# A change to a kernel

A Trainium2 kernel in raw Bass. Each change is traced through the code before it is run; then its result is given, and at the end why.

## The inputs

From the reference program:

~~~python
kernel_name = 'mk_adaln_d1_jaxref_r4_f7cf9a'
~~~

The reference program's inputs, by name, type and shape:

~~~text
L0_attn_x: float32 [4, 1024, 512]
L0_attn_ln1_g: float32 [512]
L0_attn_ln1_b: float32 [512]
L0_attn_ln2_g: float32 [512]
L0_attn_ln2_b: float32 [512]
L0_attn_tm_w: float32 [512]
L0_attn_tm_u: float32 [512]
L0_attn_tm_mu_r: float32 [512]
L0_attn_tm_mu_k: float32 [512]
L0_attn_tm_mu_v: float32 [512]
L0_attn_tm_Wr: float32 [512, 512]
L0_attn_tm_Wk: float32 [512, 512]
L0_attn_tm_Wv: float32 [512, 512]
L0_attn_tm_Wout: float32 [512, 512]
L0_attn_cm_mu_r: float32 [512]
L0_attn_cm_mu_k: float32 [512]
L0_attn_cm_Wr: float32 [512, 512]
L0_attn_cm_Wk: float32 [512, 512]
L0_attn_cm_Wv: float32 [512, 512]
L0_ffn_Wr: float32 [8, 512]
L0_ffn_Wg: float32 [8, 352, 512]
L0_ffn_Wu: float32 [8, 352, 512]
L0_ffn_Wd: float32 [8, 512, 352]
L0_ffn_Wsg: float32 [704, 512]
L0_ffn_Wsu: float32 [704, 512]
L0_ffn_Wsd: float32 [512, 704]
L0_c: float32 [4, 512]
L0_wmod: float32 [512, 3072]
~~~

## The kernel

This version passes the check below. Parts that the changes do not touch are left out, as marked.

~~~python
import math
from contextlib import ExitStack
import concourse.bass as bass
from concourse import mybir
ALU = mybir.AluOpType
ACT = mybir.ActivationFunctionType
AX = mybir.AxisListType
F32 = mybir.dt.float32
F32R = mybir.dt.float32r
I32 = mybir.dt.int32
P = 128
D = 512
C = D // P
B, T = 4, 1024
N = B * T
NT = N // P
TPB = T // P
EPS = 1e-5
E = 8
# ... lines 20 to 27 left out
NJ = NPAIR + NSINGLE
FU = 15
SPLIT = 19
# ... lines 31 to 36 left out
XS_ROWS = E * REGION + SPARE
GROUPS = [(0, 8), (8, 8), (16, 8), (24, 4), (28, 4)]
GT = max(size for _, size in GROUPS)
# ... lines 40 to 46 left out
        self.sem = sem
        self.at = {name: i + 1 for i, name in enumerate(names)}
    def done(self, n, name):
        return self.sem, n * len(self.at) + self.at[name]
# ... lines 51 to 53 left out
    def done(self, n, name):
        return self.sem_of[name], n + 1
class Tile:
    def __init__(self, pair, offset, count, first=0):
        self.pair, self.offset, self.count, self.first = pair, offset, count, first
# ... lines 59 to 75 left out
assert sum(is_single(j) for j in range(NJ)) == NSINGLE and not is_single(NJ - 1)
EARLY0 = 2 * FU
ROUTED0 = 2 * SPLIT
# ... lines 79 to 168 left out
    done = -lead
# ... lines 170 to 173 left out
        done = max(done, CHANNEL_UP_TO[n])
# ... lines 175 to 212 left out
def build(nc, io, out):
# ... lines 214 to 217 left out
    mod_d = scratch("mod_rows", [B, 6 * D])
# ... lines 219 to 223 left out
    xs_d = scratch("expert_in_rows", [XS_ROWS, D])
    ys_d = scratch("expert_out_rows", [NU * P, D])
    ctx = ExitStack()
    with ctx:
        def sem(name):
            return ctx.enter_context(nc.semaphore(name))
        def pair_of_sems(name):
            return [sem(f"{name}{p}") for p in range(2)]
        def steps(name, *names):
            return Steps(sem(name), *names)
        def flat(ap):
            return ap.rearrange("p a b -> p (a b)")
# ... lines 236 to 243 left out
        row_of_tile = tables.put("row_of_tile", [P, NJ], I32)
# ... lines 245 to 257 left out
        single_from = after_vecs.put("single_from", [P, 1, E])
# ... lines 259 to 277 left out
        first = w1_shelf
# ... lines 279 to 312 left out
        second = Shelf(nc, w1_at)
# ... lines 314 to 332 left out
        second.at = max(second.at, w1_at + 8 * 4 * C * D + 4 * (2 * D + D + 8 * D))
# ... lines 334 to 354 left out
        assert second.at <= route_at
        routing = Shelf(nc, route_at)
        slots = routing.put("slots", [P, 2, NT], I32)
        w1 = routing.put("w1", [P, NT, 1])
        w2 = routing.put("w2", [P, NT, 1])
        route = {name: routing.put("route_" + name, [P, GT, E]) for name in ("iota", "ex", "sc", "oh1", "oh2")}
        slot_f = Shelf(nc, routing.at - 2 * 4 * GT * E).put("slot_f", [P, 2 * NT, 1])
        out_slots = Shelf(nc, routing.at - 4 * GT * E).put("out_slots", [P, 2, NT], I32)
        assert GT * E == 2 * NT
# ... lines 364 to 367 left out
        region = routing.put("region", [P, 1, E])
# ... lines 369 to 371 left out
        assert routing.at <= kept_at
# ... lines 373 to 377 left out
        assert made.at <= sc_at + 4 * 2 * D
# ... lines 379 to 386 left out
        mod3 = third.put("mod3", [P, B, D])
        y_rows = third.put("y_rows", [P, 2, D])
        assert third.at <= w1_at
# ... lines 390 to 392 left out
        assert fourth.at <= route_at
        temp = Shelf(nc, w2_at + 4 * RAW)
        count = {name: temp.put("count_" + name, [P, 1, E]) for name in ("total", "padded", "even", "paired", "single", "pair_end", "single_end")}
# ... lines 396 to 404 left out
        row_f = temp.put("row_f", [P, NJ, 1])
        assert temp.at <= w2_at + 4 * (2 * RAW - D)
# ... lines 407 to 419 left out
        mod_t_in = pair_of_sems("mod_t_in")
        gb_in = sem("gb_in")
        x_in = pair_of_sems("x_in")
        h_out = pair_of_sems("h_out")
        hin_in = pair_of_sems("hin_in")
        x2_out = pair_of_sems("x2_out")
        x2_in = pair_of_sems("x2_in")
        x2r_in = pair_of_sems("x2r_in")
        xr_in = pair_of_sems("xr_in")
        xres_out = pair_of_sems("xres_out")
        h3_out = pair_of_sems("h3_out")
# ... lines 431 to 434 left out
        rs_out = sem("rs_out")
        fb_in = pair_of_sems("fb_in")
# ... lines 437 to 450 stand in the diff
        y1_in = pair_of_sems("y1_in")
        y2_in = pair_of_sems("y2_in")
        final_out = pair_of_sems("final_out")
# ... lines 454 to 490 left out
        tk_pe = steps("tk_pe", "turned", "cv")
# ... lines 492 to 508 left out
        pads_zero = sem("pads_zero")
        dn_pad = sem("dn_pad")
        raw_pad = sem("raw_pad")
        hid_pad = sem("hid_pad")
        route_vec = sem("route_vec")
        route_exp = sem("route_exp")
        route_pe = sem("route_pe")
        route_done = sem("route_done")
# ... lines 517 to 560 left out
        def mod_t_ready(t):
            batch = t.n // TPB
# ... lines 563 to 565 left out
                eng.wait_ge(h_out[p], 16 * (NT // 2))
        MOD_AT = [1, 2, 7, 8, 9, 14]
        MOD_DONE = MOD_AT[-1]
# ... lines 569 to 574 stand in the diff
        def load_raw_gu(sp, i, gu_rows):
            sp.dma_start(raw[i][:, 0:C * GU], gu_rows).then_inc(raw_gu_in[i], 16)
        def load_raw_dn(sp, i, dn_rows):
# ... lines 578 to 582 left out
        def wait_a2(eng):
            eng.wait_ge(*lg_vec.done(NT - 1, "copied"))
            for p in range(2):
                eng.wait_ge(xres_out[p], 16 * (NT // 2))
                eng.wait_ge(h3_out[p], 16 * (NT // 2))
# ... lines 588 to 593 left out
        def _(sp):
# ... lines 595 to 604 left out
            def store_mod(m):
                sp.wait_ge(mod_vec, MOD_AT[m])
                sp.dma_start(mod_d[:, m * D:(m + 1) * D], mod_rows[m]).then_inc(mod_out, 16)
# ... lines 608 to 620 left out
            for b in range(B):
                sp.dma_start(flat(mod1[:, b]), mod_d[b, 0:2 * D].partition_broadcast(P)).then_inc(mod1_in, 16)
# ... lines 623 to 628 left out
            sp.dma_start(u_bc[:], io["u"].partition_broadcast(P)).then_inc(u_in, 16)
# ... lines 630 to 635 left out
            def load_x(t):
                if t.pair is None and t.n < 3:
                    return
                row = sp.snap(t.n * P) if t.pair is not None else t.n * P
                if t.back(2).real():
                    sp.wait_ge(*lnh_vec.done(t.back(2).n, "scaled"))
                sp.dma_start(x_t[:, t.p, :], x_d[bass.ds(row, P), :]).then_inc(x_in[t.p], 16)
            def store_h(t):
                row = sp.snap(t.n * P) if t.pair is not None else t.n * P
                sp.wait_ge(*lnh_vec.done(t.n, "h"))
                sp.dma_start(h_d[bass.ds(row, P), :], h_t[:, t.p, :]).then_inc(h_out[t.p], 16)
            def spare_rows(t):
                if t.only(1):
                    for first in range(E * REGION, XS_ROWS, P):
                        sp.dma_start(xs_d[first:first + P, :], zero_rows[:]).then_inc(zero_out, 16)
            sp.wait_ge(zeroed, 1)
            def load_hin(t):
                row = sp.snap(t.n * P) if t.pair is not None else t.n * P
# ... lines 654 to 656 left out
                sp.dma_start(hin_t[:, t.p, :], h_d[bass.ds(row, P), :]).then_inc(hin_in[t.p], 16)
            def store_x2(t):
                row = sp.snap(t.n * P) if t.pair is not None else t.n * P
                sp.wait_ge(*x2_vec.done(t.n, "x2"))
                sp.dma_start(x2_d[bass.ds(row, P), :], hin_t[:, t.p, :]).then_inc(x2_out[t.p], 16)
            def load_x2(t):
                row = sp.snap(t.n * P) if t.pair is not None else t.n * P
# ... lines 664 to 666 left out
                sp.dma_start(x2_t[:, t.p, :], x2_d[bass.ds(row, P), :]).then_inc(x2_in[t.p], 16)
# ... lines 668 to 672 left out
            def load_shared_gu(i):
                sp.dma_start(flat(gu_in[i][:]), io["sh_gu"][i]).then_inc(sw_in[i], 16)
# ... lines 675 to 688 left out
            def load_gb(batch):
                sp.dma_start(gb_t[:], mod_d[batch, 5 * D:6 * D].partition_broadcast(P)).then_inc(gb_in, 16)
            def load_shared(t):
# ... lines 692 to 696 left out
                if t.pair is None and t.n == 2 * TPB + LAG + 1:
                    sp.wait_ge(*base_vec.done(TPB - 1, "gated"))
                    load_gb(1)
            def later_x2(t):
                if t.pair is not None or t.n >= 2:
                    load_x2(t)
            def load_mod(t):
                if t.n % TPB:
                    return
                batch = t.n // TPB
                if batch >= 2:
                    sp.wait_ge(*ln3_vec.done((batch - 1) * TPB - 1, "h3"))
                sp.dma_start(mod_t[:, batch % 2].rearrange("p a d -> p (a d)"),
                             mod_d[batch, 2 * D:5 * D].partition_broadcast(P)).then_inc(mod_t_in[batch % 2], 16)
# ... lines 711 to 737 left out
            def store_rs(v):
                if not 0 < v.n < 2 * FU or v.p:
# ... lines 740 to 744 left out
            def load_scattered(n):
                if n == 0:
                    sp.wait_ge(route_ones, 2)
                    sp.wait_ge(route_const, 4)
                if n >= 2:
                    sp.wait_ge(sc_out[n % 2], 32 * (n // 2))
                sp.wait_ge(h3_out[n % 2], 16 * (n // 2) + 16)
                sp.dma_start(sc_rows[:, n % 2, :], h3_d[n * P:(n + 1) * P, :]).then_inc(sc_in[n % 2], 16)
            def load_next_scattered(t):
                for n in scattered_at(t.n + 1):
                    load_scattered(n)
# ... lines 756 to 763 left out
            def time_step_and_gate_up(t):
                shared_gate_up(t)
                time_step(t)
# ... lines 767 to 780 stand in the diff
                    sp.wait_ge(sr_in[order % 2], 16 * (order // 2))
                sp.dma_start(base[:, n, :], xres_d[n * P:(n + 1) * P, :]).then_inc(sr_in[order % 2], 16)
            expert_of = {}
            def load_gu(j):
# ... lines 785 to 791 left out
                load_raw_gu(sp, j % 2, io["ex_gu"][bass.ds(expert_of[j], 1)].rearrange("a p c -> (a p) c"))
            def load_dn(j):
                if j >= 2:
                    sp.wait_ge(*rw_lo_vec.done(j - 2, "dn_lo"))
                if j >= NJ:
                    load_raw_dn(sp, j % 2, io["sh_dn"][j - NJ])
# ... lines 798 to 820 stand in the diff
                j, half = UNIT[ROUTED0 + k].load, UNIT[ROUTED0 + k].half
                column = table_column(j)
                first = sp.value_load(row_of_tile[0:1, column:column + 1], min_val=0,
                                      max_val=XS_ROWS - (P if is_single(j) else R))
                if k >= 2:
# ... lines 826 to 833 stand in the diff
                load_rows(k)
            sp.wait_ge(rs_out, 16 * FU)
            def load_base(n):
# ... lines 837 to 839 left out
            def routed_step(unit):
                if unit.k + 3 < NU:
                    load_rows(unit.k + 3)
                if unit.begins and unit.load < FU:
                    load_base(unit.load)
                elif unit.begins and SPLIT <= unit.load < NT:
                    load_residual(unit.load)
                for j, part in LO_BEFORE[unit.u] + LO_AFTER[unit.u]:
                    if j + 2 < NJ + 2:
# ... lines 849 to 854 stand in the diff
                sp.wait_ge(*cb_vec.done(q, "out"))
                sp.dma_start(out_d[2 * q * P:2 * (q + 1) * P, :].rearrange("(a p) d -> p a d", p=P),
                             cb_out[:, q % 2]).then_inc(final_out[q % 2], 16)
# ... lines 858 to 864 left out
        def _(pool):
            pool.memset(ident[:], 0.0).then_inc(const_pool, 1)
            pool.iota(keep_i[:].rearrange("p (t c) -> p t c", c=C), [[0, NT // TPB], [1, TPB], [0, C]], base=0,
# ... lines 868 to 919 left out
            def scatter(n):
                pool.wait_ge(route_vec, (group_of(n) + 1) * ROUTE_OPS)
                pool.wait_ge(sc_in[n % 2], 16 * (n // 2) + 16)
                for k in range(2):
                    pool.indirect_dma_start(xs_d, bass.IndirectOffsetOnAxis(ap=slots[:, k, n:n + 1], axis=0),
# ... lines 925 to 928 left out
            def route_consts(t):
# ... lines 930 to 937 left out
                pool.tensor_copy(region[:, 0, :], region_i[:]).then_inc(route_const, 1)
# ... lines 939 to 965 left out
            pool.memset(y_rows[:, 0, :], 0.0).then_inc(pads_zero, 1)
# ... lines 967 to 972 left out
            def scatter_last(n):
                pool.wait_ge(route_vec, (group_of(n) + 1) * ROUTE_OPS)
# ... lines 975 to 985 left out
            for pair in range(NT // 2):
                for k, (rows, arrived) in enumerate(((cb_y1, y1_in), (cb_y2, y2_in))):
                    if pair >= 2:
                        pool.wait_ge(*(cb_vec.done(pair - 2, "both") if k else cb_act.done(pair - 2, "first")))
                    for a in range(2):
                        n = 2 * pair + a
                        pool.indirect_dma_start(rows[:, pair % 2, a, :], None, ys_d,
                                                bass.IndirectOffsetOnAxis(ap=out_slots[:, k, n:n + 1], axis=0)
                                                ).then_inc(arrived[pair % 2], 16)
        @block.scalar
        def _(act):
            act.wait_ge(c_in, 16)
            act.activation(cT[:], cT[:], ACT.Silu).then_inc(silu_c, 1)
            for i, w in enumerate(ORDER):
# ... lines 1000 to 1002 left out
                act.activation(flat(hi[w][:]), staged[i], ACT.Copy).then_inc(wsplit_hi, 1)
# ... lines 1004 to 1027 left out
            def rwhi(t):
# ... lines 1029 to 1031 left out
                act.activation(flat(rw_hi[:]), PS_TR[:], ACT.Copy).then_inc(rw_act.sem, 1)
# ... lines 1033 to 1053 left out
            def k2_of(t):
                if t.back(1).real():
                    act.wait_ge(*tk_pe.done(t.back(1).n, "turned"))
# ... lines 1057 to 1060 left out
            def k2hi(t):
                if t.back(1).real():
                    act.wait_ge(*tk_pe.done(t.back(1).n, "cv"))
                act.wait_ge(*tk_pe.done(t.n, "turned"))
                act.activation(flat(k2_hi[:]), PS_TK[:], ACT.Copy).then_inc(tk_act.sem, 1)
            def h3hi(t):
# ... lines 1067 to 1070 left out
                act.activation(flat(h3_hl[:, 0]), PS_T23[:], ACT.Copy).then_inc(t3_act.sem, 1)
# ... lines 1072 to 1076 left out
            def shared_hi(t):
                if t.only(0) or t.only(2):
                    i = t.n // 2
                    act.wait_ge(sw_in[i], 16)
                    act.activation(flat(gu_hi[i][:]), flat(gu_in[i][:]), ACT.Copy).then_inc(sh_split_hi, 1)
                if t.pair is None and 3 <= t.n <= 4:
# ... lines 1083 to 1085 left out
                    act.activation(flat(dn_hi[i][:]), flat(dn_in[i][:]), ACT.Copy).then_inc(sh_split_hi, 1)
            def hidhi(u, follows=True):
# ... lines 1088 to 1090 left out
                act.activation(flat(hid_hi[:]), PS_H[:, 0:FK * P], ACT.Copy).then_inc(u_act.sem, 1)
# ... lines 1092 to 1103 left out
            def first_turned(t):
                if t.pair is None and t.n == LAG - 1:
# ... lines 1106 to 1110 left out
            def silu_of(v):
# ... lines 1112 to 1117 left out
                if v.n == 2 * FU - 1:
                    load_turned(FU + 1)
                else:
                    fused_turned(v.half + 1)
                if v.n == 2 * FU - 3:
                    act.wait_ge(*xh2_vec.done(NT - 1, "xhat"))
                    load_turned(FU)
# ... lines 1125 to 1129 left out
            def route_exp_of(g):
                if g is not None:
                    ex = route["ex"][:, 0:GROUPS[g][1], :]
                    act.wait_ge(route_vec, g * ROUTE_OPS + ROUTE_LESS_MAX)
                    act.activation(ex, ex, ACT.Exp).then_inc(route_exp, 1)
# ... lines 1135 to 1154 left out
            def routed_x_hi(k):
                if k >= 2:
                    act.wait_ge(*u_pe.done(ROUTED0 + k - 2, "up"))
                else:
                    act.wait_ge(*u_pe.done(max(u for u in UNIT if UNIT[u].early and UNIT[u].x_slot == k), "up"))
                act.wait_ge(*x_pe.done(k, "turned"))
                act.activation(flat(ex_x_hi[k % 2]), PS_X[:], ACT.Copy).then_inc(x_act.sem, 1)
            def expert_hi(j, part):
                if part == "gu":
                    act.wait_ge(*u_pe.done(LAST_OF[j - 2], "up"))
                    act.wait_ge(raw_gu_in[j % 2], 16 * (j // 2) + 16)
                    act.activation(flat(gu_hi[j % 2][:]), raw[j % 2][:, 0:C * GU], ACT.Copy).then_inc(rw_hi_act.sem, 1)
                else:
                    act.wait_ge(*u_pe.done(LAST_OF[j - 2], "down"))
                    act.wait_ge(raw_dn_in[j % 2], 32 * (j // 2) + 32)
                    act.activation(flat(dn_hi[j % 2][:]), raw[j % 2][:, C * GU:RAW], ACT.Copy).then_inc(rw_hi_act.sem, 1)
            def store_y(k):
                j, half = UNIT[ROUTED0 + k].load, UNIT[ROUTED0 + k].half
                column = table_column(j)
                first = NPAIR * R + (column - NPAIR) * P if is_single(j) else column * R + half * P
                act.wait_ge(*y_row_vec.done(k, "y"))
                act.dma_start(ys_d[first:first + P, :], y_rows[:, k % 2, :]).then_inc(ys_out[k % 2], 16)
# ... lines 1177 to 1189 stand in the diff
                unit = UNIT[u]
                for piece in HI_FIRST[u]:
                    expert_hi(*piece)
                if unit.k + 1 < NU:
                    routed_x_hi(unit.k + 1)
# ... lines 1195 to 1198 left out
                if unit.k >= NU - 2:
                    act.wait_ge(*u_pe.done(u, "up"))
                    load_turned(SPLIT + unit.k - (NU - 2))
                if unit.k >= 2:
                    store_y(unit.k - 2)
            def first_product(q):
# ... lines 1205 to 1207 left out
                elif q >= 2:
# ... lines 1209 to 1233 left out
        def _(dve):
            def split_lo(i):
                w = ORDER[i]
                dve.wait_ge(wsplit_hi, i + 1)
                dve.tensor_tensor(flat(lo[w][:]), staged[i], flat(hi[w][:]).bitcast(F32),
                                  ALU.subtract).then_inc(wsplit_lo, 1)
            def mod_row(m):
                dve.wait_ge(mod_mm, m + 1)
                step = MOD_AT[m - 1] if m else 0
                if m in (GA, GB):
                    dve.wait_ge(mod_vec, step)
                    dve.tensor_scalar(gate_sign, psum[m][0:B, :], 0.0, 2.0, ALU.is_ge, ALU.mult).then_inc(mod_vec, 1)
                    dve.tensor_scalar(gate_neg, psum[m][0:B, :], -1.0, 0.25, ALU.mult, ALU.max).then_inc(mod_vec, 1)
                    dve.wait_ge(mod_vec, step + 2)
                    dve.tensor_scalar(gate_sign, gate_sign, -1.0, None, ALU.add).then_inc(mod_vec, 1)
                    dve.tensor_tensor(gate_neg, psum[m][0:B, :], gate_neg, ALU.max).then_inc(mod_vec, 1)
                    dve.wait_ge(mod_vec, step + 4)
                    dve.tensor_tensor(mod_rows[m], gate_sign, gate_neg, ALU.mult).then_inc(mod_vec, 1)
                else:
                    dve.tensor_scalar(mod_rows[m], psum[m][0:B, :], 1.0 if m in (CA, CB) else 0.0, None,
# ... lines 1254 to 1267 left out
            dve.wait_ge(mod1_in, 16 * B)
            def split_staged(t):
                if t.pair is None and t.n == 0:
# ... lines 1271 to 1273 left out
            def split_last(t):
                if t.pair is None and t.n == 0:
# ... lines 1276 to 1288 left out
            def scaled(t):
                batch = t.n // TPB
                dve.wait_ge(*lnx_vec.done(t.n, "moments"))
                dve.scalar_tensor_tensor(xh[:], x_t[:, t.p, :], mv1[:, t.p, 0:1],
                                         mod1[:, bass.ds(batch, 1), 1, :].rearrange("p a d -> p (a d)"), ALU.subtract,
                                         ALU.mult).then_inc(lnh_vec.sem, 1)
            def h_of(t):
                batch = t.n // TPB
                if t.back(2).real():
                    dve.wait_ge(h_out[t.p], 16 * t.half)
                elif t.n == 0:
# ... lines 1300 to 1302 left out
                dve.scalar_tensor_tensor(h_t[:, t.p, :], xh[:], rstd1[:, t.p, :],
                                         mod1[:, bass.ds(batch, 1), 0, :].rearrange("p a d -> p (a d)"), ALU.mult,
# ... lines 1305 to 1317 left out
            def first_col(t):
                if t.back(1).real():
                    dve.wait_ge(*h1T_act.done(t.back(1).n, "h1T"))
                dve.tensor_tensor(h1T[:, t.p, :, 0:1], h1T[:, 1 - t.p, :, P:P + 1],
                                  keep[:, bass.ds(t.n * C, C)].unsqueeze(2), ALU.mult).then_inc(mix_vec.sem, 1)
# ... lines 1323 to 1372 left out
            def first_col_2(t):
                if t.back(1).real():
                    dve.wait_ge(*h2T_act.done(t.back(1).n, "h2T"))
                dve.tensor_tensor(h2T[:, t.p, :, 0:1], h2T[:, 1 - t.p, :, P:P + 1],
                                  keep[:, bass.ds(t.n * C, C)].unsqueeze(2), ALU.mult).then_inc(mix2_vec.sem, 1)
# ... lines 1378 to 1396 left out
            def y_of(t):
                dve.wait_ge(*tk_pe.done(t.n, "cv"))
# ... lines 1399 to 1404 left out
            def gated(t):
                dve.wait_ge(*mod_t_ready(t))
                dve.wait_ge(*res_vec.done(t.n, "x3"))
                dve.tensor_tensor(sr2[:, t.p, :], sr2[:, t.p, :], mod_t[:, t.n // TPB % 2, 0, :], ALU.mult).then_inc(res_vec.sem, 1)
# ... lines 1409 to 1477 left out
            def base_fused(tile, last_unit, follows):
                dve.wait_ge(*u_pe.done(last_unit, "down"))
                dve.wait_ge(gb_in, 16 * (tile // TPB) + 16)
# ... lines 1481 to 1489 left out
            taken = [0]
            def link(instruction):
                taken[0] += 1
                instruction.then_inc(route_vec, 1)
                dve.wait_ge(route_vec, taken[0])
            def less_max(g):
                n0, size = GROUPS[g]
                mx, ex = row["mx"][:, 0:size, :], route["ex"][:, 0:size, :]
                dve.wait_ge(*lg_vec.done(n0 + size - 1, "copied"))
                link(dve.tensor_reduce(mx[:, :, 0], logits[:, n0:n0 + size, :], AX.X, ALU.max))
                link(dve.tensor_tensor(ex, logits[:, n0:n0 + size, :], mx.to_broadcast([P, size, E]), ALU.subtract))
                assert taken[0] == g * ROUTE_OPS + ROUTE_LESS_MAX
            def best(size, w, one_hot):
                scores, tmp, iota = route["sc"][:, 0:size, :], route["ex"][:, 0:size, :], route["iota"][:, 0:size, :]
# ... lines 1504 to 1509 left out
            def softmax_and_first(g):
                n0, size = GROUPS[g]
                ex, total, rec = route["ex"][:, 0:size, :], row["sum"][:, 0:size, :], row["rec"][:, 0:size, :]
                dve.wait_ge(route_exp, g + 1)
                link(dve.tensor_reduce(total[:, :, 0], ex, AX.X, ALU.add))
                link(dve.reciprocal(rec, total))
                link(dve.tensor_tensor(route["sc"][:, 0:size, :], ex, rec.to_broadcast([P, size, E]), ALU.mult))
                dve.wait_ge(route_const, 4)
                best(size, w1[:, n0:n0 + size, :], route["oh1"][:, 0:size, :])
            def second(g):
                n0, size = GROUPS[g]
                scores, oh1, oh2 = (flat(route[name][:, 0:size, :]) for name in ("sc", "oh1", "oh2"))
                link(dve.scalar_tensor_tensor(scores, oh1, -2.0, scores, ALU.mult, ALU.add))
                best(size, w2[:, n0:n0 + size, :], route["oh2"][:, 0:size, :])
                link(dve.tensor_tensor(flat(hot[:, GT - size:GT, :]), oh1, oh2, ALU.add))
                assert taken[0] == g * ROUTE_OPS + ROUTE_HOT
            def row_slots(g):
                n0, size = GROUPS[g]
                pos, tmp, sums = route["sc"][:, 0:size, :], route["ex"][:, 0:size, :], row["s1"][:, 0:size, :]
# ... lines 1529 to 1531 left out
                assert taken[0] == g * ROUTE_OPS + ROUTE_RANK
                for k, name in enumerate(("oh1", "oh2")):
                    link(dve.tensor_tensor(tmp, route[name][:, 0:size, :], pos, ALU.mult))
                    link(dve.tensor_reduce(sums[:, :, 0], tmp, AX.X, ALU.add))
                    link(dve.tensor_copy(slots[:, k, n0:n0 + size], sums[:, :, 0]))
                assert taken[0] == (g + 1) * ROUTE_OPS
# ... lines 1538 to 1561 left out
            steady = [(logits_out, 3), (routing(3, row_slots), None), (routing(0, less_max), None),
                      (first_col_2, -1), (x3, 1), (gated, 1), (xres, 1), (mixes_2, -1), (fused_hidlo, LAG), (mix_lo_2, -1),
                      (stats_3, 1), (moments_3, 1), (xhat_2, -2), (fused_hid, LAG), (k2lo, 0), (h3lo, 2),
                      (routing(1, softmax_and_first), None), (routing(2, second), None),
# ... lines 1566 to 1581 left out
            for i in range(2):
                dve.memset(raw[i][F % P:P, RAW - D:RAW], 0.0).then_inc(raw_pad, 1)
# ... lines 1584 to 1586 left out
            def expert_tables():
                total, padded, even, paired = (count[name] for name in ("total", "padded", "even", "paired"))
                pair_end = count["pair_end"]
                iota = route["iota"][:, 0:1, :]
                link(dve.tensor_tensor(upto[:], iota.to_broadcast([P, E, E]),
# ... lines 1592 to 1597 stand in the diff
                link(dve.tensor_scalar(even_i[:], count_i[:], -R, None, ALU.bitwise_and))
                link(dve.tensor_copy(even[:, 0, :], even_i[:]))
                running(even, pair_end)
                link(dve.tensor_scalar(pair_end[:], pair_end[:], float(NPAIR * R), None, ALU.min))
# ... lines 1602 to 1608 stand in the diff
                running(single, single_end)
                link(dve.tensor_scalar(step_single[:], padded[:], -1.0, float(REGION), ALU.mult, ALU.add))
                link(dve.tensor_tensor(step_single[:, :, 0:E - 1], step_single[:, :, 0:E - 1], paired[:, :, 1:E], ALU.add))
                link(dve.tensor_scalar(step_single[:, :, E - 1:E], step_single[:, :, E - 1:E], float(SPARE_PAIRS * R), None,
                                       ALU.add))
                dve.wait_ge(table_const, 1)
                for ends, steps_of, p0, p1 in ((pair_end, step_pair, 0, NPAIR), (single_end, step_single, NPAIR, NJ)):
                    here = [P, p1 - p0, E]
# ... lines 1617 to 1622 stand in the diff
                link(dve.tensor_reduce(row_f[:, :, 0], steps_below[:], AX.X, ALU.add))
# ... lines 1624 to 1629 stand in the diff
                link(dve.tensor_tensor(single_from[:], region[:], paired[:], ALU.add))
                link(dve.tensor_scalar(begin_single[:], begin_single[:], float(NPAIR * R), None, ALU.add))
                link(dve.tensor_tensor(begin_single[:], begin_single[:], pair_end[:], ALU.subtract))
                link(dve.tensor_tensor(begin_pair[:, :, 1:E], single_end[:, :, 0:E - 1], padded[:, :, 0:E - 1], ALU.subtract))
# ... lines 1634 to 1654 stand in the diff
            def hid_of(u):
                dve.wait_ge(*u_pe.done(u - 2, "turned"))
# ... lines 1657 to 1663 stand in the diff
                order = n - FU
                dve.wait_ge(sr_in[order % 2], 16 * (order // 2) + 16)
                if n >= 2 * COMBINED_FIRST:
# ... lines 1667 to 1669 left out
            def x_lo(k):
                dve.wait_ge(*x_act.done(k, "hi"))
                dve.tensor_tensor(flat(ex_x_lo[k % 2]), PS_X[:], flat(ex_x_hi[k % 2]).bitcast(F32),
                                  ALU.subtract).then_inc(x_vec.sem, 1)
            def expert_lo(j, part):
# ... lines 1675 to 1677 left out
                dve.tensor_tensor(flat(w_lo[j % 2][:]), raw[j % 2][:, cols], flat(w_hi[j % 2][:]).bitcast(F32),
                                  ALU.subtract).then_inc(rw_lo_vec.sem, 1)
            def y_of_unit(k):
                if k >= 2:
                    dve.wait_ge(ys_out[k % 2], 16 * (k // 2))
                dve.wait_ge(*u_pe.done(ROUTED0 + k, "down"))
                dve.tensor_copy(y_rows[:, k % 2, :], PS_Y[:]).then_inc(y_row_vec.sem, 1)
# ... lines 1685 to 1701 stand in the diff
                if unit.k + 1 < NU:
                    x_lo(unit.k + 1)
                hidlo_rows(u - 1)
# ... lines 1705 to 1711 left out
                else:
                    base_of(SPLIT - 1)
            def weighted(q):
# ... lines 1715 to 1722 left out
                batch = q // (TPB // 2)
                dve.tensor_tensor(cb_out[:, p], cb_out[:, p], mod3[:, batch:batch + 1, :].to_broadcast([P, 2, D]),
                                  ALU.mult).then_inc(cb_vec.sem, 1)
            def combined(q):
# ... lines 1727 to 1729 left out
                if q >= COMBINED_FIRST:
                    for n in range(2 * q, 2 * q + 2):
                        order = n - FU
# ... lines 1733 to 1737 left out
            for u in range(LATE0, UNITS):
                unit = UNIT[u]
                pairs = [q for q in range(NT // 2) if combined_at(q) == (unit.n, unit.half)]
                if unit.n == SPLIT + 1 and not unit.half:
                    for k in range(2):
                        dve.wait_ge(fb_in[k], 16 * len(range(k, FU, 2)))
# ... lines 1744 to 1764 left out
        def _(pe):
            pe.wait_ge(silu_c, 1)
            for m in range(6):
                if m % 2 == 0:
                    pe.wait_ge(wmod_in[m // 2], 16 * C)
                for c in range(C):
                    last = pe.matmul(psum[m][0:B, :], cT[:, c, :], wmod[:, c, m * D:(m + 1) * D], start=(c == 0),
# ... lines 1772 to 1783 left out
            def r(t):
                if t.back(1).real():
                    pe.wait_ge(*sr_act.done(t.back(1).n, "sr"))
                if t.pair is None and t.n == 0:
# ... lines 1788 to 1835 left out
            def tk(t):
# ... lines 1837 to 1839 left out
                turn(pe, PS_TK, k2_t).then_inc(tk_pe.sem, 1)
            def cv(t):
# ... lines 1842 to 1846 left out
                product(pe, cv_bank(t.n)[:], chunks_of(k2_hi), chunks_of(k2_lo), chunks_of(hi["v2"]),
                        chunks_of(lo["v2"])).then_inc(tk_pe.sem, 1)
# ... lines 1849 to 1880 left out
            def fused_up(v):
# ... lines 1882 to 1896 left out
                if g is not None:
                    pe.wait_ge(route_vec, g * ROUTE_OPS + ROUTE_RANK)
# ... lines 1899 to 1911 left out
            def rank(g):
                n0, size = GROUPS[g]
                first = GT - size
                pe.wait_ge(route_ones, 2)
                pe.wait_ge(route_vec, g * ROUTE_OPS + ROUTE_HOT)
# ... lines 1917 to 1937 left out
            ramp = [(later_r2, 0), (tk, 1), (later_k2, 0), (t3, 2), (cv, 1), (router, 2), (t2, -2)]
            middle = [(r2, 0), (tk, 1), (k2, 0), (cv, 1), (fused_up, LAG), (tk, 0), (t3, 2), (cv, 0), (router, 2), (t2, -2)]
            steady = [(r2, 0), (k2, 0), (fused_up, LAG), (tk, 0), (t3, 2), (fused_down, LAG), (cv, 0),
                      (rank_in_step, None), (router, 2), (t2, -2)]
            channel_step = by_phase(before, ramp, middle, steady)
            def time_step_with_first(t):
# ... lines 1944 to 1947 left out
                elif t.only(NT + 1):
# ... lines 1949 to 1954 left out
            def up(u):
# ... lines 1956 to 1960 left out
                elif not unit.half:
# ... lines 1962 to 1964 left out
                if u == EARLY0:
                    pe.wait_ge(*lg_vec.done(NT - 1, "copied"))
                    pe.wait_ge(*u_vec.done(2 * FU - 1, "hid"))
                elif u == EARLY0 + 1:
                    pe.wait_ge(*t3_vec.done(NT - 1, "h3_lo"))
                    pe.wait_ge(*y_vec.done(NT - 1, "y"))
                else:
                    pe.wait_ge(*u_vec.done(u - 2, "hid"))
                    if u == EARLY0 + 2:
                        pe.wait_ge(route_vec, (len(GROUPS) - 1) * ROUTE_OPS + ROUTE_RANK)
# ... lines 1975 to 1983 left out
            def down(u):
                unit = UNIT[u]
                if unit.routed:
                    if unit.k:
                        pe.wait_ge(*y_row_vec.done(unit.k - 1, "y"))
                    else:
                        pe.wait_ge(*base_vec.done(SPLIT - 1, "gated"))
                    if unit.begins:
                        pe.wait_ge(*rw_lo_vec.done(unit.load, "dn_lo"))
                elif not unit.half:
# ... lines 1994 to 2001 left out
            def turn_rows(k):
                if k:
                    pe.wait_ge(*x_vec.done(k - 1, "lo"))
                pe.wait_ge(ex_in[k % 2], 16 * (k // 2) + 16)
                turn(pe, PS_X, ex_x[:, k % 2, :]).then_inc(x_pe.sem, 1)
# ... lines 2007 to 2012 stand in the diff
                    fused_last_down(u - 1)
                    continue
                if u == EARLY0 + 1:
# ... lines 2016 to 2023 stand in the diff
    import numpy as np
    import concourse.bacc as bacc
# ... lines 2026 to 2047 left out
    out = nc.dram_tensor("out", (B, T, D), F32, kind="ExternalOutput").ap()
# ... lines 2049 to 2051 left out
~~~

## The check

Each version is built for the chip and then run in the instruction-level simulator with its race detector on. The run must end, and the outputs must be finite and agree with the reference within bounds. A version can fail by a data race, a semaphore race, a deadlock, NaN or inf, wrong values, a read of memory that it has not written, or a refusal by the build. The simulator fills memory that was never written with NaN and refuses most reads of bytes that still belong to an earlier tile.

## Change 1, to the kernel above

~~~diff
--- before.py
+++ after.py
@@ -437,14 +437,14 @@
         zero_out = sem("zero_out")
         raw_gu_in = pair_of_sems("raw_gu_in")
         raw_dn_in = pair_of_sems("raw_dn_in")
-        mod3_in = sem("mod3_in")
+        mod3_in, mod3_late_in = sem("mod3_in"), sem("mod3_late_in")
         sx_in = pair_of_sems("sx_in")
         sr_in = pair_of_sems("sr_in")
         sc_in = pair_of_sems("sc_in")
         sc_out = pair_of_sems("sc_out")
         sc_last_in = pair_of_sems("sc_last_in")
         sc_last_out = sem("sc_last_out")
-        pad_out = sem("pad_out")
+        pad_out = pair_of_sems("pad_out")
         tail_out = sem("tail_out")
         ex_in = pair_of_sems("ex_in")
         ys_out = pair_of_sems("ys_out")
@@ -569,6 +569,9 @@
         CONSTS = 5
         ROUTE_OPS = 25
         ROUTE_LESS_MAX, ROUTE_HOT, ROUTE_RANK = 2, 17, 19
+        EARLY_BATCHES = range(FU // TPB, (SPLIT - 1) // TPB + 1)
+        PAD_ROWS_AT = len(GROUPS) * ROUTE_OPS + 3
+        SHIFTS_AT = PAD_ROWS_AT + 35
         def bridge(dve, which, reached):
             dve.wait_ge(*reached)
             dve.tensor_copy(bridge_col[:, which:which + 1], eps[:])
@@ -767,14 +770,11 @@
             joined(lead, time_lag, time_step_and_gate_up, channel_step_and_rows)
             def load_last_scattered(n):
                 sp.dma_start(last_rows(n), h3_d[n * P:(n + 1) * P, :]).then_inc(sc_last_in[n // 30], 16)
-            wait_a2(sp)
-            for n in range(24, 26):
-                load_scattered(n)
-            for n in range(26, 30):
-                load_last_scattered(n)
-            sp.wait_ge(raw_pad, 2)
-            for b in range(B):
-                sp.dma_start(mod3[:, b, :], mod_d[b, 5 * D:6 * D].partition_broadcast(P)).then_inc(mod3_in, 16)
+            sp.wait_ge(*tk_pe.done(NT - 1, "cv"))
+            def load_mod3(b, arrived):
+                sp.dma_start(mod3[:, b, :], mod_d[b, 5 * D:6 * D].partition_broadcast(P)).then_inc(arrived, 16)
+            for b in EARLY_BATCHES:
+                load_mod3(b, mod3_in)
             def load_residual(n):
                 order = n - FU
                 if order >= 2:
@@ -798,23 +798,35 @@
                 else:
                     load_raw_dn(sp, j % 2, io["ex_dn"][bass.ds(expert_of[j], 1)].rearrange("a f d -> (a f) d"))
             def pad_rows(e):
+                if e >= 2:
+                    sp.wait_ge(pad_out[e % 2], 16 * (e // 2))
                 first = sp.value_load(pad_row[0:1, e:e + 1], min_val=e * REGION, max_val=e * REGION + N)
-                sp.dma_start(xs_d[bass.ds(first, P), :], y_rows[:, 0, :]).then_inc(pad_out, 16)
+                sp.dma_start(xs_d[bass.ds(first, P), :], y_rows[:, 0, :]).then_inc(pad_out[e % 2], 16)
+            wait_a2(sp)
+            for n in range(24, 26):
+                load_scattered(n)
+            for n in range(26, 30):
+                load_last_scattered(n)
             for n in range(FU, FU + 2):
                 load_residual(n)
             sp.wait_ge(*base_vec.done(FU - 1, "base"))
             sp.dma_start(xres_d[(FU - 1) * P:FU * P, :], rs_t[:]).then_inc(rs_out, 16)
-            for n in range(FU + 2, SPLIT):
-                load_residual(n)
+            sp.wait_ge(pads_zero, 1)
+            sp.wait_ge(route_vec, PAD_ROWS_AT)
+            for e in range(E // 2):
+                pad_rows(e)
             for n in range(30, NT):
                 sp.wait_ge(sc_out[n % 2], 32 * 13)
                 load_last_scattered(n)
+            for e in range(E // 2, E):
+                pad_rows(e)
+            sp.wait_ge(raw_pad, 2)
             sp.wait_ge(route_done, 1)
             load_gu(0)
             load_dn(0)
-            sp.wait_ge(pads_zero, 1)
-            for e in range(E):
-                pad_rows(e)
+            for n in range(FU + 2, SPLIT):
+                load_residual(n)
+            sp.wait_ge(route_vec, SHIFTS_AT)
             load_gu(1)
             load_dn(1)
             def load_rows(k):
@@ -826,8 +838,8 @@
                     sp.wait_ge(*x_pe.done(k - 2, "turned"))
                 sp.dma_start(ex_x[:, k % 2, :], xs_d[bass.ds(first + half * P, P), :]).then_inc(ex_in[k % 2], 16)
             sp.wait_ge(h3T_out, 16 * NT)
-            sp.wait_ge(pad_out, 16 * E)
             for p in range(2):
+                sp.wait_ge(pad_out[p], 16 * (E // 2))
                 sp.wait_ge(sc_out[p], 32 * 13)
             sp.wait_ge(sc_last_out, 32 * (NT - 26))
             for k in range(3):
@@ -849,6 +861,9 @@
                         (load_gu if part == "gu" else load_dn)(j + 2)
             load_gu(2)
             load_dn(2)
+            for b in range(B):
+                if b not in EARLY_BATCHES:
+                    load_mod3(b, mod3_late_in)
             for u in range(ROUTED0, LATE0):
                 routed_step(UNIT[u])
             for q in range(COMBINED_FIRST):
@@ -1177,13 +1192,14 @@
             for u in range(EARLY0, ROUTED0):
                 unit = UNIT[u]
                 hidhi(u - 1)
+                if u == ROUTED0 - 1:
+                    routed_x_hi(0)
                 for piece in HI_FIRST[u]:
                     expert_hi(*piece)
                 silu(u, unit.slot)
                 if unit.half and unit.n + 2 < SPLIT:
                     act.wait_ge(*u_pe.done(u, "up"))
                     load_turned(unit.n + 2)
-            routed_x_hi(0)
             act.wait_ge(h3T_out, 16 * NT)
             expert_hi(0, "dn")
             for u in range(ROUTED0, LATE0):
@@ -1592,6 +1608,7 @@
                                        route["iota"][:, 0, :].unsqueeze(2).to_broadcast([P, E, E]), ALU.is_le))
                 link(dve.tensor_tensor(total[:], carry[:], region[:], ALU.subtract))
                 link(dve.tensor_copy(pad_row[:], carry[:, 0, :]))
+                assert taken[0] == PAD_ROWS_AT
                 link(dve.tensor_scalar(count_i[:], total[:, 0, :], float(P - 1), None, ALU.add))
                 link(dve.tensor_scalar(count_i[:], count_i[:], -P, None, ALU.bitwise_and))
                 link(dve.tensor_copy(padded[:, 0, :], count_i[:]))
@@ -1602,7 +1619,7 @@
                 link(dve.tensor_copy(paired[:], pair_end[:]))
                 link(dve.tensor_tensor(paired[:, :, 1:E], pair_end[:, :, 1:E], pair_end[:, :, 0:E - 1], ALU.subtract))
                 link(dve.tensor_scalar(step_pair[:], paired[:], -1.0, float(REGION), ALU.mult, ALU.add))
-            def tile_tables():
+            def tile_ends():
                 padded, paired, single = (count[name] for name in ("padded", "paired", "single"))
                 pair_end, single_end = count["pair_end"], count["single_end"]
                 link(dve.tensor_tensor(single[:], padded[:], paired[:], ALU.subtract))
@@ -1617,6 +1634,8 @@
                     link(dve.tensor_tensor(below[:, p0:p1, :], ends[:].to_broadcast(here), first_row[:, p0:p1, :], ALU.is_le))
                     link(dve.tensor_tensor(steps_below[:, p0:p1, :], below[:, p0:p1, :], steps_of[:].to_broadcast(here),
                                            ALU.mult))
+            def tile_tables():
+                paired = count["paired"]
                 link(dve.tensor_reduce(eid_f[:, :, 0], below[:], AX.X, ALU.add))
                 link(dve.tensor_scalar(eid_f[:], eid_f[:], float(E - 1), None, ALU.min))
                 link(dve.tensor_copy(eid[:], eid_f[:, :, 0]))
@@ -1624,6 +1643,10 @@
                 link(dve.tensor_tensor(row_f[:, :, 0], row_f[:, :, 0], first_row[:, :, 0], ALU.add))
                 link(dve.tensor_tensor(row_f[:, NPAIR:NJ, :], row_f[:, NPAIR:NJ, :],
                                        paired[:, :, 0:1].to_broadcast([P, NSINGLE, 1]), ALU.add))
+                dve.tensor_copy(row_of_tile[:], row_f[:, :, 0]).then_inc(route_done, 1)
+            def slot_shifts():
+                padded, paired, single = (count[name] for name in ("padded", "paired", "single"))
+                pair_end, single_end = count["pair_end"], count["single_end"]
                 begin_pair, begin_single = shift["pair"], shift["single"]
                 link(dve.tensor_tensor(begin_pair[:], pair_end[:], paired[:], ALU.subtract))
                 link(dve.tensor_tensor(begin_single[:], single_end[:], single[:], ALU.subtract))
@@ -1634,21 +1657,26 @@
                 link(dve.tensor_scalar(begin_pair[:, :, 1:E], begin_pair[:, :, 1:E], -1.0, -float(NPAIR * R + REGION),
                                        ALU.mult, ALU.add))
                 link(dve.tensor_tensor(begin_pair[:, :, 1:E], begin_pair[:, :, 1:E], pair_end[:, :, 0:E - 1], ALU.add))
-                dve.tensor_copy(row_of_tile[:], row_f[:, :, 0]).then_inc(route_done, 1)
-            def result_slots():
+                assert taken[0] == SHIFTS_AT, taken[0]
+            every = [P, 2 * NT, E]
+            def slots_past(which):
                 past = y_rows[:, 1, :].rearrange("p (n e) -> p n e", e=E)
-                every = [P, 2 * NT, E]
-                link(dve.tensor_copy(slot_f[:, :, 0], flat(slots[:])))
-                for froms, name, added in ((region, "pair", "sc"), (single_from, "single", "ex")):
+                if which == 0:
+                    link(dve.tensor_copy(slot_f[:, :, 0], flat(slots[:])))
+                for froms, name, added in (((region, "pair", "sc"), (single_from, "single", "ex"))[which],):
                     link(dve.tensor_tensor(past, slot_f[:].to_broadcast(every), froms[:].to_broadcast(every), ALU.is_ge))
                     link(dve.tensor_tensor(past, past, shift[name][:].to_broadcast(every), ALU.mult))
                     link(dve.tensor_reduce(flat(route[added][:]), past, AX.X, ALU.add))
+            def first_slots():
+                slots_past(0)
+            def result_slots():
+                slots_past(1)
                 for added in ("sc", "ex"):
                     link(dve.tensor_tensor(slot_f[:, :, 0], slot_f[:, :, 0], flat(route[added][:]), ALU.add))
                 dve.tensor_copy(flat(out_slots[:]), slot_f[:, :, 0]).then_inc(slots_done, 1)
             LAST = len(GROUPS) - 1
-            BEFORE_HID = {0: (softmax_and_first, second), 2: (expert_tables,), 3: (result_slots,)}
-            AFTER_HID = {1: (row_slots,), 2: (tile_tables,)}
+            BEFORE_HID = {0: (softmax_and_first, second), 2: (expert_tables,), 3: (tile_tables,), 4: (first_slots,)}
+            BEHIND_HID = {1: (row_slots,), 2: (tile_ends,), 3: (slot_shifts,), 4: (result_slots,)}
             def pieces(table, u):
                 for piece in table.get(u - EARLY0, ()):
                     piece(*([LAST] if piece in (softmax_and_first, second, row_slots) else []))
@@ -1657,7 +1685,9 @@
                 hid_rows(u, UNIT[u].slot, UNIT[u].slot)
             def base_of(n):
                 if n == FU:
-                    dve.wait_ge(mod3_in, 16 * B)
+                    dve.wait_ge(mod3_in, 16 * len(EARLY_BATCHES))
+                elif n == SPLIT:
+                    dve.wait_ge(mod3_late_in, 16 * (B - len(EARLY_BATCHES)))
                 dve.wait_ge(*u_pe.done(2 * n + 1 + (0 if n < SPLIT else NU), "down"))
                 dve.wait_ge(*base_vec.done(n - 1, "base"))
                 dve.tensor_tensor(gated_t[:], PS_Y[:], mod3[:, n // TPB, :], ALU.mult).then_inc(base_vec.sem, 1)
@@ -1685,17 +1715,18 @@
             for u in range(EARLY0, ROUTED0):
                 unit = UNIT[u]
                 hidlo_rows(u - 1)
+                if u == ROUTED0 - 1:
+                    x_lo(0)
                 pieces(BEFORE_HID, u)
                 for piece in LO_BEFORE[u]:
                     expert_lo(*piece)
                 hid_of(u)
+                pieces(BEHIND_HID, u)
                 if not unit.half:
                     if unit.n == FU:
                         base_fused(FU - 1, 2 * FU - 1, True)
                     else:
                         base_of(unit.n - 1)
-                pieces(AFTER_HID, u)
-            x_lo(0)
             expert_lo(0, "dn")
             for u in range(ROUTED0, LATE0):
                 unit = UNIT[u]
@@ -2007,6 +2038,8 @@
             for u in range(EARLY0, UNITS):
                 if ROUTED0 <= u < LATE0 - 1:
                     turn_rows(u + 1 - ROUTED0)
+                elif u == ROUTED0 - 1:
+                    turn_rows(0)
                 turn_hid(u - 1)
                 up(u)
                 if u == EARLY0:
@@ -2016,8 +2049,6 @@
                     pe.wait_ge(*u_vec.done(EARLY0, "hid"))
                     rank(len(GROUPS) - 1)
                 down(u - 1)
-                if u == ROUTED0 - 1:
-                    turn_rows(0)
             turn_hid(UNITS - 1)
             down(UNITS - 1)
 def kernel(**inputs):
~~~

### Trace

1. The diff, in order.
- Semaphores: `mod3_late_in` is new; `pad_out` becomes a pair.
- Constants: `EARLY_BATCHES`, `PAD_ROWS_AT`, `SHIFTS_AT`.
- SP: two batches of `mod3` load behind `tk_pe.done(NT - 1, "cv")`, ahead of `wait_a2`. The `raw_pad` wait moves to just before `load_gu(0)`.
- SP: `pad_rows` runs earlier in two halves. Residuals 17 and 18 move behind `load_dn(0)`. `load_gu(1)` gets a `SHIFTS_AT` wait.
- SP: `load_rows` waits for both pad semaphores. The other `mod3` batches load after `load_dn(2)`.
- ACT: `routed_x_hi(0)` moves into unit `ROUTED0 - 1`.
- DVE: the table code is cut into `tile_ends`, `tile_tables`, `slot_shifts`, `first_slots` and `result_slots`. `BEHIND_HID` runs before `base_of`, and `x_lo(0)` moves into the last early unit.
- PE: `turn_rows(0)` moves to the head of unit `ROUTED0 - 1`.

2. Batch numbers. `FU // TPB` = 15 // 8 = 1 and (19 - 1) // 8 + 1 = 3, so the early batches are 1 and 2. `base_of(15)` reads batch 1; 16, 17 and 18 read batch 2. The wait is 16 * 2 = 32, the total of two DMAs, so no partial count is relied on. The late semaphore also gets 32 from batches 0 and 3, and `base_of(SPLIT)` waits for 32.

3. Does a reader touch batch 0 or 3 before `base_of(19)`? `weighted(q)` reads batch q // 4, so q = 0 reads batch 0. It needs gathered rows, which need stored results of the routed units. The late loop waits for `fb_in` at `unit.n == SPLIT + 1`, the unit where `base_of(19)` would stand. The order inside that unit is in left-out lines, so a small doubt remains.

4. Is the `mod3` memory free at the new time? The old load stood behind `wait_a2` and `raw_pad`; the new one stands only behind the last `cv`. That product reads `hi["v2"]` and `lo["v2"]`, and its wait orders every earlier PE read and what fed them. The start of `third` is left out, so what lay under batches 1 and 2 cannot be read. `mod_d` was complete long before, since SP had to load `gb_t` from the same columns of it. This remains the main memory doubt.

5. Do the build assertions hold? `taken[0]` is 125 after `row_slots(4)`. `upto`, `total` and `pad_row` give 128 = `PAD_ROWS_AT`. The links after that:
- `count_i` twice and `padded`: 3; `even_i` and `even`: 5.
- `running(even, pair_end)`, its body left out; two links (product and reduce) would give 7.
- The min, `paired` twice and `step_pair`: 11.
- `single`: 12; `running`: 14; `step_single` three times: 17.
- Two passes of `below` and `steps_below`: 21.
- `eid_f` twice and `eid`: 24; `row_f` three times: 27.
- `begin_pair` and `begin_single`: 29; `single_from`: 30; `begin_single` twice: 32; `begin_pair` three times: 35.

The sum is 35 with two links per `running`, which fits `SHIFTS_AT`.

6. Does `load_gu(1)` overwrite live tables? `temp` starts at `w2_at + 4 * RAW`, apparently inside the second raw buffer, so `count` and `row_f` lie there. `slot_shifts` now reads `paired`, `padded` and the ends after `route_done`. `sp.wait_ge(route_vec, SHIFTS_AT)` comes after its last link, and the unlinked `row_of_tile` copy is covered by `route_done`. The later slot pieces read `shift`, `region` and `single_from`, which the old `result_slots` also read after `route_done` with no guard against that load. The new wait covers the moved reads.

7. SP pad rows. `pad_row` is the third link, and SP waits for 128. For e = 2 the wait is `pad_out[0]` ≥ 16; e = 4: 32; e = 7: `pad_out[1]` ≥ 48. At most one DMA is in flight per semaphore, as the skill's DMA page (DMA: Bandwidth & Descriptors) asks. The final waits are 64 each, four pads per parity. The source `y_rows[:, 0, :]` is guarded by `pads_zero`. `y_of_unit(0)` needs the down product of unit 38, thus `ex_in`, thus SP past both pad waits. No overwrite.

8. Early deadlock. SP now needs 128 before loading rows 30 and 31. DVE gets there at u = 32, before `hid_of(32)`. It needs `rank(4)` by PE at u = 31, which waits for `u_vec` of unit 30 and the one-hot count. `row_slots` stands after `hid_of(31)` as before. Nothing there needs rows 30 and 31.

9. `route_done` now comes at u = 33, before `hid_of(33)`, and `SHIFTS_AT` after it. An ACT `expert_hi(0, "gu")` in an early unit waits for `LAST_OF[-2]`'s "up" and for raw data. In the old order, one at u ≤ 32 would already have blocked `hid_of(32)`. At u = 33 DVE needs only `hidhi(32)`, which precedes `HI_FIRST[33]`. Load 1 would matter only with a piece at u ≤ 33; such a piece waits for the last shared "up" of its slot, near units 36 and 37. The table itself is left out.

10. Residuals. `load_residual(17)` waits for `sr_in[0]` ≥ 16, and `base_of(17)` at u = 36 waits for 32. SP needs only u = 33 work before it. No cycle.

11. Last early unit, u = 37. PE does `turn_rows(0)` (needs `ex_in[0]`), `turn_hid(36)`, `up(37)`, `down(36)`. The SP chain to `load_rows(0)` needs `SHIFTS_AT`, pads, scatters and `h3T_out`, none tied to PE unit 37 in printed lines. ACT does `hidhi(36)`, then `routed_x_hi(0)`, which may wait for `up(37)`. Printed `up` waits name `u_vec` of unit 35, not ACT's `silu(37)`, so it can run. DVE's `x_lo(0)` waits only for that ACT copy and stands after `hidlo_rows(36)`, so `down(36)` is fed.

12. Banks and x slots. `PS_X` is already used beside `PS_H` and `PS_Y` in the routed units. `turn_rows(1)` waits for `x_vec.done(0, "lo")`. `x_lo` inherits the ACT wait on the last early reader of slot 0. No unordered pair appears.

13. Slot pieces. `slots_past(0)` writes `route["sc"]` and `slots_past(1)` writes `route["ex"]`; `slot_f` changes only after both, as before. `past` holds 64 * 8 = 512 = D elements. `slots_done` comes after the adds. `LAST` goes only to the three pieces that take an argument.

14. Weighing. No printed line gives a failure. The riskiest new access is `load_gu(1)` over the tables, closed by `sp.wait_ge(route_vec, SHIFTS_AT)`. Next is the early `mod3` load, which leans on the `cv` wait and an unprinted layout. The forecast is a pass, with a data race as the main alternative.

Verdict before the run: it passes the check (chance of passing: 77 in 100).

### Result

The version passed the check.

## Why change 1 passed

A near version failed with a semaphore race:

~~~text
SemaphoreRace: SP (I-1088) waits for semaphore $159 pad_out >= 16, which can be met by SP (I-1071) (incremented it to 16) and also by SP (I-1085) (incremented it to 32): on hardware the wait may pass after either.
~~~

From that version to this one (the hunks that bear on the fault; 4 others are left out):

~~~diff
--- before.py
+++ after.py
@@ -445,5 +445,5 @@
         sc_last_in = pair_of_sems("sc_last_in")
         sc_last_out = sem("sc_last_out")
-        pad_out = sem("pad_out")
+        pad_out = pair_of_sems("pad_out")
         tail_out = sem("tail_out")
         ex_in = pair_of_sems("ex_in")
@@ -800,7 +800,7 @@
             def pad_rows(e):
                 if e >= 2:
-                    sp.wait_ge(pad_out, 16 * (e - 1))
+                    sp.wait_ge(pad_out[e % 2], 16 * (e // 2))
                 first = sp.value_load(pad_row[0:1, e:e + 1], min_val=e * REGION, max_val=e * REGION + N)
-                sp.dma_start(xs_d[bass.ds(first, P), :], y_rows[:, 0, :]).then_inc(pad_out, 16)
+                sp.dma_start(xs_d[bass.ds(first, P), :], y_rows[:, 0, :]).then_inc(pad_out[e % 2], 16)
             wait_a2(sp)
             for n in range(24, 26):
@@ -839,6 +839,6 @@
                 sp.dma_start(ex_x[:, k % 2, :], xs_d[bass.ds(first + half * P, P), :]).then_inc(ex_in[k % 2], 16)
             sp.wait_ge(h3T_out, 16 * NT)
-            sp.wait_ge(pad_out, 16 * E)
             for p in range(2):
+                sp.wait_ge(pad_out[p], 16 * (E // 2))
                 sp.wait_ge(sc_out[p], 32 * 13)
             sp.wait_ge(sc_last_out, 32 * (NT - 26))
~~~

The easiest place to break is `pad_rows(e)`, which now runs in two halves and throttles itself: from `e >= 2` it waits for an earlier store.

In the near version all eight stores added 16 to one semaphore, and `sp.wait_ge(pad_out, 16 * (e - 1))` asked for 16 at e = 2 while pads 0 and 1 were both in flight. The message gives exactly this: `pad_out >= 16` can be met by one SP store at 16 and by another at 32. That I-1071 and I-1085 are pads 0 and 1 is likely, since the message prints no pad number. The rule comes from the message. The Trainium skill's page "DMA: Bandwidth & Descriptors" agrees: two DMAs in flight on one semaphore can fill each other's count.

The passing line is `sp.wait_ge(pad_out[e % 2], 16 * (e // 2))`. At e = 2, `pad_out[0]` holds at most pad 0's 16. At e = 4 it asks for 32, and pad 0 was already awaited, so only pad 2 can meet it. At e = 7, `pad_out[1]` needs 48, met by pad 5 alone. Each wait names the full total issued on its semaphore. The closing waits, `16 * (E // 2)` = 64 for each parity, cover all eight pads before `load_rows`.

The trace in hindsight. The forecast was right. Step 7 decided it: thresholds 16, 32 and 48, at most one store in flight per semaphore, and 64 at the end all recount. Step 5's 35 links recount too, 128 + 35 = 163 for `SHIFTS_AT`, given two links per `running`. The pass settles, for the simulator only, the early `mod3` layout doubt in step 4, the late-batch order in step 3 and the `LO_BEFORE`/`HI_FIRST` tables in step 9. Steps 3, 4, 5 and 9 rested on left-out lines; step 6 placed the tables only by "apparently", and the body of `load_gu` is partly left out. Nothing here was run on a chip.

To carry over. When a stream of DMAs gains waits between its own transfers, check that each wait asks for the whole total issued so far on its semaphore, or that each increment it leaves out is ordered after those it counts. If two transfers may be in flight and a wait counts only one of them, give each slot its own semaphore and recount the thresholds for the first, a middle and the last trip.
